# Interleaved projection loop in norm_project, and the stack loader and its semaphores moved from attend to module and build level

A Trainium2 kernel in raw Bass, reviewed for correctness before it was run.

## The reference

~~~python
import numpy as np
import jax
import jax.numpy as jnp
def _softmax(x, axis=-1):
    return jax.nn.softmax(x, axis=axis)
def _gelu(x):
    return jax.nn.gelu(x, approximate=True)
def _silu(x):
    return jax.nn.silu(x)
def _sigmoid(x):
    return jax.nn.sigmoid(x)
def _layernorm(x, axis=-1, eps=1e-05):
    m = jnp.mean(x, axis=axis, keepdims=True)
    v = jnp.var(x, axis=axis, keepdims=True)
    return (x - m) / jnp.sqrt(v + eps)
def _scatter_add(tgt, idx, src, axis=0):
    return tgt.at[idx].add(src)
def _segment_sum(src, seg, n):
    return jax.ops.segment_sum(src, seg, n)
kernel_name = 'mk_prb_d1_jaxref_r4_77c99b'
def setup_inputs(seed: int=0):
    np.random.seed(seed)
    _w = jnp.asarray
    def _L0_attn_setup():
        import jax, jax.numpy as jnp
        import numpy as np
        B, N, D = (2, 512, 256)
        H, WS = (16, 128)
        DH = D // H
        HALF = WS // 2
        key = jax.random.key(seed)
        ks = jax.random.split(key, 5)
        return {'x': jax.random.normal(ks[0], (B, N, D), dtype=jnp.float32), 'Wqkv': jax.random.normal(ks[1], (D, 3 * D), dtype=jnp.float32) * 0.02, 'bqkv': jax.random.normal(ks[2], (3 * D,), dtype=jnp.float32) * 0.02, 'Wout': jax.random.normal(ks[3], (D, D), dtype=jnp.float32) * 0.02, 'bout': jax.random.normal(ks[4], (D,), dtype=jnp.float32) * 0.02}
    _L0_attn_in = _L0_attn_setup()
    def _L0_ffn_setup():
        import jax, jax.numpy as jnp
        import numpy as np
        NEG_INF = -1e+30
        def _moe_forward(x, router_w, router_b, w1, b1, w2, b2, top_k=2):
            B, S, D = x.shape
            E = router_w.shape[1]
            logits = jnp.einsum('bsd,de->bse', x, router_w) + router_b
            top_vals, top_idx = jax.lax.top_k(logits, top_k)
            keep = jax.nn.one_hot(top_idx, E, dtype=logits.dtype).sum(-2) > 0
            sparse_logits = jnp.where(keep, logits, NEG_INF)
            gating = jax.nn.softmax(sparse_logits, axis=-1)
            xf = x.reshape(-1, D)
            gf = gating.reshape(-1, E)
            h = jax.nn.relu(jnp.einsum('td,edh->eth', xf, w1) + b1[:, None, :])
            y = jnp.einsum('eth,ehd->etd', h, w2) + b2[:, None, :]
            out = jnp.einsum('etd,te->td', y, gf)
            return out.reshape(B, S, D)
        key = jax.random.key(seed)
        ks = jax.random.split(key, 5)
        B, S, D, E, H = (2, 512, 256, 8, 1024)
        scale = 0.02
        return {'x': jax.random.normal(ks[0], (B, S, D), dtype=jnp.float32), 'router_w': jax.random.normal(ks[1], (D, E), dtype=jnp.float32) * scale, 'router_b': jnp.zeros((E,), dtype=jnp.float32), 'w1': jax.random.normal(ks[2], (E, D, H), dtype=jnp.float32) * scale, 'b1': jnp.zeros((E, H), dtype=jnp.float32), 'w2': jax.random.normal(ks[3], (E, H, D), dtype=jnp.float32) * scale, 'b2': jnp.zeros((E, D), dtype=jnp.float32)}
    _L0_ffn_in = _L0_ffn_setup()
    _d = {'L0_attn_x': _L0_attn_in['x'], 'L0_attn_Wqkv': _L0_attn_in['Wqkv'], 'L0_attn_bqkv': _L0_attn_in['bqkv'], 'L0_attn_Wout': _L0_attn_in['Wout'], 'L0_attn_bout': _L0_attn_in['bout'], 'L0_ffn_router_w': _L0_ffn_in['router_w'], 'L0_ffn_router_b': _L0_ffn_in['router_b'], 'L0_ffn_w1': _L0_ffn_in['w1'], 'L0_ffn_b1': _L0_ffn_in['b1'], 'L0_ffn_w2': _L0_ffn_in['w2'], 'L0_ffn_b2': _L0_ffn_in['b2']}
    _x0 = _d['L0_attn_x']
    _d['L0_attn_x'] = jax.random.normal(jax.random.fold_in(jax.random.key(seed), 1), (8, 512, 256), dtype=_x0.dtype)
    del _x0
    return _d
def reference(L0_attn_x, L0_attn_Wqkv, L0_attn_bqkv, L0_attn_Wout, L0_attn_bout, L0_ffn_router_w, L0_ffn_router_b, L0_ffn_w1, L0_ffn_b1, L0_ffn_w2, L0_ffn_b2):
    def _L0_attn_ref(x, Wqkv, bqkv, Wout, bout):
        import jax, jax.numpy as jnp
        import numpy as np
        B, N, D = (2, 512, 256)
        H, WS = (16, 128)
        DH = D // H
        HALF = WS // 2
        b, n, d = x.shape
        scale = DH ** (-0.5)
        qkv = x @ Wqkv + bqkv
        q, k, v = jnp.split(qkv, 3, axis=-1)
        def heads(t):
            return t.reshape(b, n, H, DH).transpose(0, 2, 1, 3)
        q, k, v = (heads(q), heads(k), heads(v))
        scores = jnp.einsum('bhid,bhjd->bhij', q, k) * scale
        idx = jnp.arange(n)
        band = jnp.abs(idx[:, None] - idx[None, :]) <= HALF
        neg = jnp.asarray(jnp.finfo(scores.dtype).min, scores.dtype)
        scores = jnp.where(band[None, None], scores, neg)
        attn = jax.nn.softmax(scores, axis=-1)
        out = jnp.einsum('bhij,bhjd->bhid', attn, v)
        out = out.transpose(0, 2, 1, 3).reshape(b, n, d)
        return out @ Wout + bout
    def _L0_ffn_ref(x, router_w, router_b, w1, b1, w2, b2):
        import jax, jax.numpy as jnp
        import numpy as np
        NEG_INF = -1e+30
        def _moe_forward(x, router_w, router_b, w1, b1, w2, b2, top_k=2):
            B, S, D = x.shape
            E = router_w.shape[1]
            logits = jnp.einsum('bsd,de->bse', x, router_w) + router_b
            top_vals, top_idx = jax.lax.top_k(logits, top_k)
            keep = jax.nn.one_hot(top_idx, E, dtype=logits.dtype).sum(-2) > 0
            sparse_logits = jnp.where(keep, logits, NEG_INF)
            gating = jax.nn.softmax(sparse_logits, axis=-1)
            xf = x.reshape(-1, D)
            gf = gating.reshape(-1, E)
            h = jax.nn.relu(jnp.einsum('td,edh->eth', xf, w1) + b1[:, None, :])
            y = jnp.einsum('eth,ehd->etd', h, w2) + b2[:, None, :]
            out = jnp.einsum('etd,te->td', y, gf)
            return out.reshape(B, S, D)
        return _moe_forward(x, router_w, router_b, w1, b1, w2, b2, top_k=2)
    x = L0_attn_x
    xn = _layernorm(x, axis=-1)
    x = x + _L0_attn_ref(xn, L0_attn_Wqkv, L0_attn_bqkv, L0_attn_Wout, L0_attn_bout) + _L0_ffn_ref(xn, L0_ffn_router_w, L0_ffn_router_b, L0_ffn_w1, L0_ffn_b1, L0_ffn_w2, L0_ffn_b2)
    return x
_drawn_inputs = setup_inputs
def setup_inputs(seed=0):
    import zlib
    import numpy as np
    out = dict(_drawn_inputs(seed))
    spreads = {'L0_ffn_router_b': (0.0, 0.303), 'L0_ffn_b1': (0.0, 0.537), 'L0_ffn_b2': (0.0, 0.1)}
    factors = {'L0_attn_Wqkv': 6.085, 'L0_attn_bqkv': 7.665, 'L0_attn_Wout': 5.009, 'L0_attn_bout': 2.933}
    for name, (base, spread) in spreads.items():
        noise = np.random.default_rng([zlib.crc32(name.encode()), seed]).standard_normal(out[name].shape)
        drawn = base * np.exp(spread * noise) if base else spread * noise
        out[name] = jnp.asarray(drawn.astype(out[name].dtype))
    for name, factor in factors.items():
        out[name] = (out[name] * factor).astype(out[name].dtype)
    return out
~~~

## The kernel before

This version passed the check below.

Parts that the change does not touch are left out, as marked.

~~~python
from contextlib import ExitStack
import concourse.bass as bass
from concourse import mybir
from concourse.alu_op_type import AluOpType as ALU
F32 = mybir.dt.float32
F32R = mybir.dt.float32r
I32 = mybir.dt.int32
U32 = mybir.dt.uint32
ACT = mybir.ActivationFunctionType
AX = mybir.AxisListType.X
P = 128
B, N, D = 8, 512, 256
T = B * N
H, DH = 16, 16
HALF = 64
E, F = 8, 1024
DC = D // P
FC = F // P
TB = N // P
NT = T // P
HC = P // DH
ROWS = 2 * P
STEPS = (2 * T + E * (ROWS - 1)) // ROWS
RING = 3
assert STEPS % RING == 0
SLOTS = STEPS * ROWS
HT = SLOTS // P
EPS = 1e-5
GP = 2
WIDE = 3 * D + 2 * E
QW = N + HALF
QK_SPLIT = 4 * 2 * DC * N
SCALE = -DH ** -0.5
FAR = 3.0e38
ds = bass.ds
class Shared:
    def __init__(self, inputs):
        self.x, self.Wqkv, self.bqkv, self.bqk_cols = (inputs[n] for n in ("x", "Wqkv", "bqkv", "bqk_cols"))
        self.Wout, self.bout = inputs["Wout"], inputs["bout"]
        self.router_w, self.router_b = inputs["router_w"], inputs["router_b"]
        self.w1, self.b1_cols, self.w2, self.b2 = (inputs[n] for n in ("w1", "b1_cols", "w2", "b2"))
START = 1
def start(eng, sems):
    for sem in sems:
        eng.sem_inc(sem, START)
def norm_project(nc, g):
    with ExitStack() as ctx:
        def sb(name, shape, dt=F32):
            return ctx.enter_context(nc.sbuf_tensor(name, shape, dt))
        by = {"sp": [], "pool": [], "v": [], "act": [], "pe": []}
        def sem(name, engine):
            by[engine].append(ctx.enter_context(nc.semaphore(name)))
            return by[engine][-1]
        ps = ctx.enter_context(nc.psum_tensor("ps_project", [P, 8, 512], F32))
        w_raw = sb("w_raw", [P, DC, 3 * D])
        w_hi = sb("w_hi", [P, DC, WIDE], F32R)
        w_lo = sb("w_lo", [P, DC, 3 * D], F32R)
        rw_raw = sb("rw_raw", [P, DC, E])
# ... lines 59 to 103 left out
        xn_rows = g.xn_dram.rearrange("(b t p) d -> b p t d", t=TB, p=P)
        def v_tiles(n):
            return ps[:, bank_v + 2 * n:bank_v + 2 * n + 2, 0:D].rearrange("p t (c d) -> p t c d", c=DC)
        with nc.Block() as block:
            @block.sync
            def _(sp):
                start(sp, by["sp"])
                sp.sem_inc(s_qkstore, 64)
                def load(b, par):
                    sp.dma_start(x[:, par], x_rows[ds(b, 1)].rearrange("b p t d -> (b p) t d")
                                 ).then_inc(s_x, 16)
# ... lines 115 to 121 left out
                with sp.Fori(0, B // 2) as pair:
                    for par in range(2):
                        b = 2 * pair + par
                        sp.wait_ge(s_x, 16 * b + 32 + START)
                        sp.sem_inc(g.tick, 1)
                        sp.wait_ge(s_xn, b + 1 + START)
                        sp.sem_inc(g.tick, 1)
                        load((b + 2) % B, par)
                        sp.wait_ge(s_xnout, 16 * b + START)
                        sp.sem_inc(g.tick, 1)
                        sp.dma_start(xn_rows[ds(b, 1)].rearrange("b p t d -> (b p) t d"),
                                     xn[:, par]).then_inc(s_xnout, 16)
                        for half in range(2):
                            m = slice(half * DC, (half + 1) * DC)
                            sp.wait_ge(s_qklo, 4 * b + DC * half + DC + START)
                            sp.sem_inc(g.tick, 1)
                            for split, of in ((g.hi_dram, qk_hi), (g.lo_dram, qk_lo)):
                                sp.dma_start(split[ds(b, 1), m].rearrange("b m p n -> (b p) m n"),
                                             of[:, par, m]).then_inc(s_qkstore, 16)
                sp.wait_ge(s_xnout, 16 * B + START)
                sp.wait_ge(s_qkstore, 64 * B + 64 + START)
# ... lines 143 to 153 left out
            def _(v):
                start(v, by["v"])
                def statistics(b, ring):
                    v.wait_ge(s_x, 16 * b + 16 + START)
                    for t in range(TB):
# ... lines 159 to 167 left out
                def inverse_root(b):
# ... lines 169 to 179 left out
                    v.scalar_tensor_tensor(out=shift[:], in0=mv[:, :, 0], scalar=-1.0, in1=rstd[:],
                                           op0=ALU.mult, op1=ALU.mult).then_inc(s_rstd, 1)
                def lo_of_tokens(b, ring):
                    for c in range(DC):
                        v.wait_ge(s_hi, 2 * b + c + 1 + START)
                        v.tensor_tensor(xt_lo[:, ring, c], ps[:, bank_t[c], :], xt_hi[:, ring, c].bitcast(F32),
                                        ALU.subtract).then_inc(s_lo, 1)
                statistics(0, 0)
                inverse_root(0)
                v.wait_ge(s_whi, 3 + START)
                v.wait_ge(s_bq, 2 + START)
                v.scalar_tensor_tensor(out=w_lo[:, :, 0:D], in0=w_raw[:, :, 0:D], scalar=SCALE,
                                       in1=w_hi[:, :, 0:D].bitcast(F32), op0=ALU.mult, op1=ALU.subtract
                                       ).then_inc(s_wlo, 1)
                v.tensor_tensor(w_lo[:, :, D:3 * D], w_raw[:, :, D:3 * D], w_hi[:, :, D:3 * D].bitcast(F32),
                                ALU.subtract).then_inc(s_wlo, 1)
                v.tensor_tensor(w_hi[:, :, 3 * D + E:WIDE], rw_raw[:], w_hi[:, :, 3 * D:3 * D + E].bitcast(F32),
                                ALU.subtract).then_inc(s_wlo, 1)
                lo_of_tokens(0, 0)
                statistics(1, 1)
                with v.Fori(0, B // 2) as pair:
                    for par in range(2):
                        b = 2 * pair + par
                        inverse_root(b + 1)
                        for m in range(2 * DC):
                            v.wait_ge(s_qkhi, 4 * b + m + 1 + START)
                            v.scalar_tensor_tensor(out=qk_lo[:, par, m].bitcast(F32R), in0=ps[:, bank_qk[m % 2], :],
                                                   scalar=b_s[:, m:m + 1], in1=qk_hi[:, par, m],
                                                   op0=ALU.add, op1=ALU.subtract).then_inc(s_qklo, 1)
                        v.wait_ge(s_xn, b + 2 + START)
                        statistics(b + 2, par)
                        lo_of_tokens(b + 1, 1 - par)
                        for n in range(2):
                            v.wait_ge(s_vhi, 2 * b + n + 1 + START)
                            v.tensor_tensor(g.v_of(b, 1, 2 * n).bitcast(F32R), v_tiles(n),
                                            g.v_of(b, 0, 2 * n), ALU.subtract).then_inc(s_vlo, 1)
                        lg_ps = ps[:, bank_v:bank_v + TB, D:D + 2 * E]
                        v.tensor_tensor(lg[:], lg_ps[:, :, E:2 * E],
                                        rb[:].unsqueeze(1).to_broadcast([P, TB, E]), ALU.add
                                        ).then_inc(s_lglo, 1)
                        v.wait_ge(s_lglo, b + 1 + START)
                        v.tensor_tensor(g.logits[:, ds(b * TB, TB), :], lg_ps[:, :, 0:E], lg[:], ALU.add
                                        ).then_inc(s_lgout, 1)
                v.wait_ge(s_lgout, B + START)
            @block.scalar
            def _(act):
                start(act, by["act"])
                def variance_root(b):
                    act.wait_ge(s_var, b + 1 + START)
                    act.activation(root[:], var[:], ACT.Sqrt).then_inc(s_root, 1)
                def hi_of_tokens(b, ring):
                    for c in range(DC):
                        act.wait_ge(s_tr, 2 * b + c + 1 + START)
                        act.activation(xt_hi[:, ring, c], ps[:, bank_t[c], :], ACT.Copy).then_inc(s_hi, 1)
                def norm(b, ring, fresh=False):
                    act.wait_ge(s_rstd, b + 1 + START)
# ... lines 236 to 239 left out
                    for t in range(TB):
                        ins = act.activation(xn[:, ring, t, :], x[:, ring, t, :], ACT.Identity,
                                             bias=shift[:, t:t + 1], scale=rstd[:, t:t + 1])
                    ins.then_inc(s_xn, 1)
                variance_root(0)
                norm(0, 0, True)
                act.wait_ge(s_w, 64 + START)
                act.activation(w_hi[:, :, 0:D], w_raw[:, :, 0:D], ACT.Copy, scale=SCALE).then_inc(s_whi, 1)
                act.activation(w_hi[:, :, D:3 * D], w_raw[:, :, D:3 * D], ACT.Copy).then_inc(s_whi, 1)
                act.activation(b_s[:, 0:DC], b_qk[:, 0:DC], ACT.Copy, scale=SCALE).then_inc(s_bq, 1)
                act.activation(b_s[:, DC:2 * DC], b_qk[:, DC:2 * DC], ACT.Copy).then_inc(s_bq, 1)
                act.activation(w_hi[:, :, 3 * D:3 * D + E], rw_raw[:], ACT.Copy).then_inc(s_whi, 1)
                hi_of_tokens(0, 0)
                variance_root(1)
                act.wait_ge(s_bq, 2 + START)
                with act.Fori(0, B // 2) as pair:
                    for par in range(2):
                        b = 2 * pair + par
                        for m in range(2 * DC):
                            act.wait_ge(s_qk, 4 * b + m + 1 + START)
                            if m == 0:
                                act.wait_ge(s_qkstore, 64 * b + START)
                                act.sem_inc(g.tick, 1)
                            act.activation(qk_hi[:, par, m].bitcast(F32R), ps[:, bank_qk[m % 2], :], ACT.Identity,
                                           bias=b_s[:, m:m + 1]).then_inc(s_qkhi, 1)
                            if m == 0:
                                norm(b + 1, 1 - par)
                        hi_of_tokens(b + 1, 1 - par)
                        variance_root(b + 2)
                        for n in range(2):
                            act.wait_ge(s_v, 2 * b + n + 1 + START)
                            act.activation(g.v_of(b, 0, 2 * n).bitcast(F32R), v_tiles(n), ACT.Copy).then_inc(s_vhi, 1)
            @block.tensor
            def _(pe):
                start(pe, by["pe"])
                pe.wait_ge(s_ident, 2 + START)
                def transpose_tokens(b, ring):
                    pe.wait_ge(s_xn, b + 1 + START)
                    for c in range(DC):
                        for t in range(TB):
                            ins = pe.transpose(ps[:, bank_t[c], t * P:(t + 1) * P],
                                               xn[:, ring, t, c * P:(c + 1) * P], g.ident[:])
                        ins.then_inc(s_tr, 1)
                transpose_tokens(0, 0)
                pe.wait_ge(s_wlo, 3 + START)
                with pe.Fori(0, B // 2) as pair:
                    for par in range(2):
                        b = 2 * pair + par
                        hi, lo = xt_hi[:, par], xt_lo[:, par]
                        pe.wait_ge(s_lo, 2 * b + 2 + START)
                        for m in range(4):
                            pe.wait_ge(s_qklo, 4 * b + max(m - 1, 0) + START)
                            n = 0
                            for c in range(DC):
                                for w, xx in ((w_hi, hi), (w_hi, lo), (w_lo, hi)):
                                    ins = pe.matmul(ps[:, bank_qk[m % 2], :], w[:, c, m * P:(m + 1) * P],
                                                    xx[:, c, :], start=(n == 0), stop=(n == 5))
                                    n += 1
                            ins.then_inc(s_qk, 1)
                        transpose_tokens(b + 1, 1 - par)
                        pe.wait_ge(s_vlo, 2 * b + START)
                        pe.wait_ge(s_lgout, b + START)
                        for t in range(TB):
                            n = 0
                            for c in range(DC):
                                for xx, w, end in ((hi, w_hi, WIDE), (hi, w_lo, 3 * D), (lo, w_hi, WIDE)):
                                    ins = pe.matmul(ps[:, bank_v + t, 0:end - 2 * D], xx[:, c, t * P:(t + 1) * P],
                                                    w[:, c, 2 * D:end], start=(n == 0), stop=(n == 5),
                                                    skip_group_check=True)
                                    n += 1
                            if t % 2:
                                ins.then_inc(s_v, 1)
def route(nc, g):
    with ExitStack() as ctx:
        def sb(name, shape, dt=F32):
            return ctx.enter_context(nc.sbuf_tensor(name, shape, dt))
        by = {"sp": [], "pool": [], "v": [], "act": [], "pe": []}
        def sem(name, engine):
            by[engine].append(ctx.enter_context(nc.semaphore(name)))
            return by[engine][-1]
        ps = ctx.enter_context(nc.psum_tensor("ps_route", [P, 4, 512], F32))
        before = sb("before", [P, P])
        ones = sb("ones", [P, P])
# ... lines 323 to 360 left out
        with nc.Block() as block:
# ... lines 362 to 385 left out
            def _(v):
# ... lines 387 to 394 left out
                for n in range(2):
# ... lines 396 to 406 left out
                    if n == 0:
                        v.scalar_tensor_tensor(out=rest[:], in0=pick[:, 0], scalar=-FAR, in1=left,
                                               op0=ALU.mult, op1=ALU.add).then_inc(s_v, 1)
                        v.wait_ge(s_v, 6 + START)
                v.tensor_tensor(ratio[:], top[:, 1, :], top[:, 0, :], ALU.subtract).then_inc(s_gap, 1)
                v.tensor_tensor(both[:], pick[:, 0], pick[:, 1], ALU.add).then_inc(s_pick, 1)
                v.wait_ge(s_exp, 1 + START)
# ... lines 414 to 437 left out
                v.wait_ge(s_v, 19 + START)
                v.tensor_tensor(first_row[:], steps_end[:], steps[:], ALU.subtract).then_inc(s_v, 1)
                v.wait_ge(s_v, 20 + START)
                v.tensor_scalar(first_row[:], first_row[:], float(ROWS), None, ALU.mult)
                v.tensor_tensor(through[:], through[:], count[:], ALU.subtract).then_inc(s_v, 1)
                v.wait_ge(s_v, 21 + START)
                v.tensor_tensor(earlier[:], in_tile[:], through[:].rearrange("p e t -> p t e"), ALU.add).then_inc(s_v, 1)
# ... lines 445 to 482 left out
def attend(nc, g):
    with ExitStack() as ctx:
        def sb(name, shape, dt=F32):
            return ctx.enter_context(nc.sbuf_tensor(name, shape, dt))
        by = {"sp": [], "pool": [], "v": [], "act": [], "pe": []}
        def sem(name, engine):
            by[engine].append(ctx.enter_context(nc.semaphore(name)))
            return by[engine][-1]
        W = 2 * P
        SPAN = 3 * W + P
        ps = ctx.enter_context(nc.psum_tensor("ps_attend", [P, 8, 512], F32))
        wo_hi = sb("wo_hi", [P, DC, D], F32R)
        wo_lo = sb("wo_lo", [P, DC, D], F32R)
        b_o = sb("b_o", [P, D])
        b_v = sb("b_v", [P, DC])
        band = sb("band", [P, W])
        edge = sb("edge", [P, P])
        late = sb("late", [P, P])
        v_m = sb("v_m", [P, 2, 2, TB, P], F32R)
        q_st, k_st = g.q_st, g.k_st
        q_heads = q_st[:, HALF:HALF + 4 * GP * QW].rearrange("p (r a h n) -> p r a h n", r=2, a=GP, h=2)[:, :, :, :, 0:N]
        spare = g.spare
        wt = g.pool[:, spare:spare + 2 * SPAN].rearrange("p (r w) -> p r w", r=2)
        wo_raw = g.pool[:, spare + 2 * SPAN:spare + 2 * SPAN + DC * D].rearrange("p (c d) -> p c d", c=DC)
        xb = g.pool[:, spare + 2 * SPAN + DC * D:spare + 2 * SPAN + DC * D + TB * D].rearrange(
            "p (t d) -> p t d", t=TB)
        low = sb("low", [P, 2, TB])
        total = sb("total", [P, DC, TB, HC])
        inv_s = sb("inv_s", [P, TB, HC])
        inv = sb("inv", [P, TB, HC, DH])
        inv_t = sb("inv_t", [P, N])
        pt = sb("pt", [P, 2, 2, SPAN], F32R)
        a_hi = sb("a_hi", [P, DC, N], F32R)
        a_lo = sb("a_lo", [P, DC, N], F32R)
        entry = sb("entry_b", [P, 2 * TB, 2])
        entry_at = sb("entry_at_b", [P, 2 * TB], U32)
        s_in = sem("s_in", "sp")
        s_const = sem("s_const", "pool")
        s_wohi = sem("s_wohi", "act")
        s_wolo = sem("s_wolo", "v")
        s_xb = sem("s_xb", "sp")
        s_out = sem("s_out", "sp")
        s_wload = sem("s_wload", "sp")
        s_stack = [sem("s_stack0", "sp"), sem("s_stack1", "sp")]
        s_bias = sem("s_bias", "pe")
        s_bo = sem("s_bo", "v")
        s_vz = sem("s_vz", "pool")
        s_vm = sem("s_vm", "pool")
        s_s = sem("s_s", "pe")
        s_low = sem("s_low", "v")
        s_exp = sem("s_exp3", "act")
        s_t = sem("s_t", "pe")
        s_phi = sem("s_phi", "act")
        s_plo = sem("s_plo", "v")
        s_pv = sem("s_pv", "pe")
        s_rec = sem("s_rec", "v")
        s_invt = sem("s_invt", "pe")
        s_inv = sem("s_inv", "v")
        s_invs = sem("s_invs", "act")
        s_a = sem("s_a", "v")
        s_ahi = sem("s_ahi", "act")
        s_alo = sem("s_alo", "v")
        s_proj = sem("s_proj", "pe")
        s_done = sem("s_done", "v")
        s_biased = sem("s_biased", "pool")
        s_entry = sem("s_entry", "pool")
        s_rows = sem("s_rows", "sp")
        s_sent = ctx.enter_context(nc.semaphore("s_sent"))
        bank_s, bank_t, bank_o, bank_m = ((0, 1), (2, 3)), (4, 5), 6, 7
        heads = DC * HC
        STACK = 12 * 16
        x_rows = g.x.rearrange("b (t p) d -> b p t d", p=P)
        out_rows = g.out.rearrange("b (t p) d -> b p t d", p=P)
        def at_tile(i):
            return slice(W * i, W * i + (P if i == TB - 1 else W))
        hi_rows = g.hi_dram.rearrange("b (w c) (a h r) n -> b w c h r a n", w=2, h=2, r=DH)
        lo_rows = g.lo_dram.rearrange("b (w c) (a h r) n -> b w c h r a n", w=2, h=2, r=DH)
        GROUPS = heads // (2 * GP)
        def each_batch(eng, batch):
            batch(0, True, False)
            with eng.Fori(1, B - 1) as b:
                batch(b, False, False)
            batch(B - 1, False, True)
        with nc.Block() as block:
            @block.sync
            def _(sp):
                start(sp, by["sp"])
                sp.dma_start(wo_raw, g.Wout.rearrange("(c p) n -> p c n", p=P)).then_inc(s_in, 16)
                sp.dma_start(b_o[:], g.bout.partition_broadcast(P)).then_inc(s_in, 16)
                sp.dma_start(b_v[:], g.bqkv[2 * D:3 * D].rearrange("(c p) -> p c", p=P),
                             allow_slow_non_contiguous=True).then_inc(s_in, 16)
                def load_stack(b, n):
                    src, c = (b, n * 2 * GP // HC) if n < GROUPS else (b + 1, 0)
                    a, ring = n * GP % (HC // 2), n % 2
                    for h in range(2):
                        for at, q, k in ((0, hi_rows, hi_rows), (1, hi_rows, lo_rows), (2, lo_rows, hi_rows)):
                            rows = slice(h * HALF + at * DH, h * HALF + (at + 1) * DH)
                            sp.dma_start(q_heads[rows, ring, :, h].bitcast(F32),
                                         q[ds(src, 1), 0, c, h, :, a:a + GP].rearrange("b r a n -> (b r) a n")
                                         ).then_inc(s_stack[ring], 16)
                            sp.dma_start(k_st[rows, ring].bitcast(F32),
                                         k[ds(src, 1), 1, c, h, :, a:a + GP].rearrange("b r a n -> (b r) a n")
                                         ).then_inc(s_stack[ring], 16)
                def next_stack(b, n):
                    sp.wait_ge(s_s, heads * b + 2 * GP * (n - 1) + START)
                    sp.sem_inc(g.tick, 1)
                    load_stack(b, n)
                load_stack(0, 0)
                load_stack(0, 1)
                def batch(b, first, last=False):
                    next_stack(b, 2)
                    if not first:
                        sp.wait_ge(s_done, 2 * b + START)
                        sp.sem_inc(g.tick, 1)
                        sp.dma_start(out_rows[ds(b - 1, 1)].rearrange("b p t d -> (b p) t d"), xb
                                     ).then_inc(s_out, 16)
                        sp.wait_ge(s_out, 16 * b + START)
                        sp.sem_inc(g.tick, 1)
                    sp.dma_start(xb, x_rows[ds(b, 1)].rearrange("b p t d -> (b p) t d")).then_inc(s_xb, 16)
                    next_stack(b, 3)
                    if not first:
# ... lines 604 to 610 left out
                    if last:
# ... lines 612 to 614 left out
                        for half in range(2):
                            m = slice(half * FC // 2, (half + 1) * FC // 2)
                            sp.wait_ge(s_vm, heads * b + HC * (half + 1) + START)
                            sp.dma_start(g.w2_of(b - 1)[:, m],
                                         g.w2[ds(b - 1, 1)].rearrange("e (m p) d -> (e p) m d", p=P)[:, m]
                                         ).then_inc(s_wload, 16)
                        sp.wait_ge(s_done, 2 * b + 2 + START)
                        sp.dma_start(out_rows[ds(b, 1)].rearrange("b p t d -> (b p) t d"), xb).then_inc(s_out, 16)
                    else:
                        next_stack(b, 4)
# ... lines 625 to 633 left out
            def _(pool):
# ... lines 635 to 649 left out
                pool.wait_ge(s_vz, 6 + START)
                pool.tensor_copy(edge[HALF:P, :], late[HALF:P, :]).then_inc(s_const, 1)
                pool.wait_ge(s_const, 2 + START)
                for ring in range(2):
                    pool.memset(v_m[:, ring].bitcast(F32), 0.0).then_inc(s_const, 1)
                pool.wait_ge(s_const, 4 + START)
                def copy_entries(b, first):
# ... lines 657 to 665 left out
                    pool.sem_inc(g.tick, 1)
                def send(at):
                    pool.indirect_dma_start(
                        g.table_dram, bass.IndirectOffsetOnAxis(ap=entry_at[:, at:at + 1], axis=0),
                        entry[:, at, :], None, bounds_check=SLOTS - 1, oob_is_err=False).then_inc(s_sent, 16)
                def batch(b, first, last):
                    for n in range(heads):
# ... lines 673 to 696 left out
            def _(v):
# ... lines 698 to 714 left out
                def lo_of_weights(b, k, h):
# ... lines 716 to 718 left out
                    v.tensor_tensor(lo[:, f:l], ps[:, bank_t[h], 0:l - f], hi[:, f:l].bitcast(F32),
                                    ALU.subtract).then_inc(s_plo, 1)
                def invert(b, c):
                    u = 2 * b + c
                    v.wait_ge(s_exp, heads * b + HC * (c + 1) + START)
                    v.reciprocal(inv_s[:], total[:, c]).then_inc(s_rec, 1)
                    v.wait_ge(s_rec, u + 1 + START)
                    v.tensor_copy(inv[:], inv_s[:].unsqueeze(3).to_broadcast([P, TB, HC, DH])).then_inc(s_inv, 1)
                def normalise(u):
                    v.wait_ge(s_pv, HC * (u + 1) + START)
                    v.wait_ge(s_invs, u + 1 + START)
                    v.tensor_tensor(inv_t[:], ps[:, bank_o, :], inv_t[:], ALU.mult).then_inc(s_a, 1)
                def lo_of_output(u, c):
                    v.wait_ge(s_ahi, u + 1 + START)
                    v.tensor_tensor(a_lo[:, c], inv_t[:], a_hi[:, c].bitcast(F32), ALU.subtract).then_inc(s_alo, 1)
                def add_projected(b, h, bank=bank_m):
                    v.wait_ge(s_biased, b + 1 + START)
# ... lines 736 to 768 left out
            def _(act):
# ... lines 770 to 781 left out
                def hi_of_weights(b, k, fresh):
# ... lines 783 to 785 left out
                    for h in range(2):
                        act.wait_ge(s_t, 2 * m + h + 1 + START)
                        f, l = h * 512, min(SPAN, h * 512 + 512)
                        act.activation(pt[:, k % 2, 0, f:l], ps[:, bank_t[h], 0:l - f], ACT.Copy).then_inc(s_phi, 1)
                def inverse_out(u, fresh):
                    act.wait_ge(s_invt, u + 1 + START)
                    if not fresh:
                        act.wait_ge(s_alo, u + START)
                    act.activation(inv_t[:, HALF:N], ps[:, bank_m, 0:N - HALF], ACT.Copy)
                    act.activation(inv_t[:, 0:HALF], ps[:, bank_m, N - HALF:N], ACT.Copy).then_inc(s_invs, 1)
                def hi_of_output(u, c, fresh):
                    act.wait_ge(s_a, u + 1 + START)
                    if not fresh:
                        act.wait_ge(s_proj, u - c + START)
                    act.activation(a_hi[:, c], inv_t[:], ACT.Copy).then_inc(s_ahi, 1)
                exponentials(0, 0, 0)
                exponentials(0, 0, 1)
                exponentials(0, 1, 0)
                def batch(b, first, last):
                    for n in range(heads):
# ... lines 806 to 812 left out
                        if first and n == 2:
                            act.wait_ge(s_in, 48 + START)
                            act.activation(wo_hi[:], wo_raw, ACT.Copy).then_inc(s_wohi, 1)
                        if not (last and n + 2 >= heads):
                            exponentials(b, n + 2, 0)
                each_batch(act, batch)
                inverse_out(2 * B - 1, False)
                hi_of_output(2 * B - 1, DC - 1, False)
            @block.tensor
            def _(pe):
                start(pe, by["pe"])
                def scores(b, k, fresh=False):
                    m, ring = heads * b + k, k % 2
                    group, a, h = k // (2 * GP), k // 2 % GP, k % 2
                    if k % (2 * GP) == 0:
                        pe.wait_ge(s_stack[group % 2], STACK * (GROUPS // 2 * b + group // 2 + 1) + START)
                    if not fresh:
                        pe.wait_ge(s_low, 2 * m - 2 + START)
                    at = (2 * GP * (group % 2) + 2 * a + h) * QW
                    q = q_st[:, at:at + QW + HALF]
                    kk = k_st[:, group % 2, a]
                    for i in range(TB - 1):
                        pe.matmul(ps[:, bank_s[ring][i // 2], W * (i % 2):W * (i % 2) + W],
                                  q[:, P * (i + 1):P * (i + 2)], kk[:, P * i:P * i + W], start=True, stop=True)
                    out = ps[:, bank_s[ring][1], W:W + P]
                    pe.matmul(out, q[:, N:N + P], kk[:, N - P:N], start=True, stop=False)
                    pe.matmul(out, q[:, 0:P], kk[:, 0:P], start=False, stop=True).then_inc(s_s, 1)
                def transposes(b, k, fresh):
                    m, ring = heads * b + k, k % 2
                    pe.wait_ge(s_exp, m + 1 + START)
                    order = (2 * W + P, 3 * W, 0, P, W, W + P, 2 * W)
# ... lines 844 to 910 left out
def experts(nc, g):
    with ExitStack() as ctx:
        def sb(name, shape, dt=F32):
            return ctx.enter_context(nc.sbuf_tensor(name, shape, dt))
        by = {"sp": [], "pool": [], "v": [], "act": [], "pe": []}
        def sem(name, engine):
            by[engine].append(ctx.enter_context(nc.semaphore(name)))
            return by[engine][-1]
        def dma_sem(name):
            return ctx.enter_context(nc.semaphore(name))
        ps = ctx.enter_context(nc.psum_tensor("ps_experts", [P, 8, 512], F32))
# ... lines 922 to 962 left out
        FG, MG = F // 2, FC // 2
# ... lines 964 to 966 left out
        with nc.Block() as block:
# ... lines 968 to 979 left out
            def _(pool):
                start(pool, by["pool"])
                def gather(s, row_step, ring):
                    pool.tensor_copy(index[:, ring], g.rows[:, ds(2 * row_step, 2), 0].bitcast(U32)).then_inc(s_idx, 1)
                    pool.wait_ge(s_idx, s + 1 + START)
                    pool.sem_inc(g.tick, 1)
# ... lines 986 to 995 left out
                with pool.Fori(0, STEPS // RING) as trip:
                    for turn in range(RING):
# ... lines 998 to 1003 left out
                        gather(s + 2, (s + 2) % STEPS, (turn + 2) % RING)
                        pool.tensor_copy(target[:], g.rows[:, ds(2 * s, 2), 0].bitcast(U32)).then_inc(s_target, 1)
                        pool.wait_ge(s_target, s + 1 + START)
                        pool.sem_inc(g.tick, 1)
# ... lines 1008 to 1020 left out
            def _(v):
                start(v, by["v"])
                def lo_of_w1(s, e, n):
                    v.wait_ge(s_w1hi, 2 * s + n + 1 + START)
                    cols = slice(n * FG, (n + 1) * FG)
                    v.tensor_tensor(w1_lo[:, :, cols], g.w1_of(e)[:, :, cols], w1_hi[:, :, cols].bitcast(F32),
                                    ALU.subtract).then_inc(s_w1lo, 1)
                def lo_of_w2(s, e, n):
                    v.wait_ge(s_w2hi, 2 * s + n + 1 + START)
                    m = slice(n * MG, (n + 1) * MG)
                    v.tensor_tensor(w2_lo[:, m], g.w2_of(e)[:, m], w2_hi[:, m].bitcast(F32),
                                    ALU.subtract).then_inc(s_w2lo, 1)
                def lo_of_rows(s):
                    v.wait_ge(s_xhi, s + 1 + START)
                    v.tensor_tensor(xt_lo[:].rearrange("p c n -> p (c n)"), ps[:, bank_t, :],
                                    xt_hi[:].rearrange("p c n -> p (c n)").bitcast(F32),
                                    ALU.subtract).then_inc(s_xlo, 1)
                def hidden(s, n):
                    v.wait_ge(s_hid, 4 * s + n + 1 + START)
                    v.tensor_copy(h_hi[:, 2 * n:2 * n + 2], hid[:, n % 2]).then_inc(s_hhi, 1)
                    v.wait_ge(s_hhi, 4 * s + n + 1 + START)
                    v.tensor_tensor(h_lo[:, 2 * n:2 * n + 2], hid[:, n % 2],
                                    h_hi[:, 2 * n:2 * n + 2].bitcast(F32), ALU.subtract).then_inc(s_h, 1)
                for ring in range(RING):
                    v.memset(xg[:, ring], 0.0).then_inc(s_xz, 1)
# ... lines 1046 to 1075 left out
            def _(act):
                start(act, by["act"])
                def hi_of_w1(e, n):
                    cols = slice(n * FG, (n + 1) * FG)
                    act.activation(w1_hi[:, :, cols], g.w1_of(e)[:, :, cols], ACT.Copy).then_inc(s_w1hi, 1)
                def hi_of_w2(e, n):
                    m = slice(n * MG, (n + 1) * MG)
                    act.activation(w2_hi[:, m], g.w2_of(e)[:, m], ACT.Copy).then_inc(s_w2hi, 1)
                def hi_of_rows(s):
                    act.wait_ge(s_tr, s + 1 + START)
# ... lines 1086 to 1088 left out
                def hidden(s, e, n):
                    act.wait_ge(s_l1, 4 * s + n + 1 + START)
                    act.sem_inc(g.tick, 1)
                    act.wait_ge(s_h, (4 * s + n - 1 if n > 1 else 4 * s) + START)
                    act.sem_inc(g.tick, 1)
                    for j in range(2):
# ... lines 1095 to 1172 left out
def build(nc, g):
    with ExitStack() as ctx:
        def sb(name, shape, dt=F32):
            return ctx.enter_context(nc.sbuf_tensor(name, shape, dt))
        g.xn_dram = nc.dram_tensor("xn_rows", (T, D), F32).ap()
        g.hi_dram = nc.dram_tensor("qk_hi", (B, 2 * DC, P, N), F32).ap()
        g.lo_dram = nc.dram_tensor("qk_lo", (B, 2 * DC, P, N), F32).ap()
        g.table_dram = nc.dram_tensor("table", (SLOTS, 2), F32).ap()
# ... lines 1181 to 1188 left out
        g.logits = g.pool[:, QK_SPLIT:QK_SPLIT + NT * E].rearrange("p (t e) -> p t e", e=E)
        g.rows = sb("rows", [P, HT, 2])
        g.step_expert = sb("step_expert", [P, STEPS], I32)
        per_chunk = per_batch // DC
        def v_chunk(b, c):
            return g.pool[:, ds(b * per_batch + start + c * per_chunk, per_chunk)].rearrange("p (h d) -> p h d", d=P)
        def v_of(b, split, t):
            return g.pool[:, ds(b * per_batch + start, per_batch)].rearrange(
                "p (c s t d) -> p s t c d", c=DC, s=2, t=TB)[:, split, t:t + 2]
        def w1_of(e):
            return g.pool[:, ds(e * per_expert, DC * F)].rearrange("p (c f) -> p c f", c=DC)
        def w2_of(e):
            return g.pool[:, ds(e * per_expert + DC * F, FC * D)].rearrange("p (m d) -> p m d", m=FC)
        g.v_of, g.v_chunk, g.w1_of, g.w2_of = v_of, v_chunk, w1_of, w2_of
        g.tick = ctx.enter_context(nc.semaphore("tick"))
        with ExitStack() as front:
            g.q_st = front.enter_context(nc.sbuf_tensor("q_st", [P, 4 * GP * QW + HALF], F32R))
            g.k_st = front.enter_context(nc.sbuf_tensor("k_st", [P, 2, GP, N], F32R))
            norm_project(nc, g)
            route(nc, g)
            attend(nc, g)
        experts(nc, g)
def lay_out(inputs):
    import numpy as np
    arrays = {name.split("_", 2)[2]: np.ascontiguousarray(a) for name, a in inputs.items()}
    arrays["bqk_cols"] = np.ascontiguousarray(arrays["bqkv"][:2 * D].reshape(2 * DC, P).T)
    arrays["b1_cols"] = np.ascontiguousarray(arrays["b1"].reshape(E * FC, P).T)
    return arrays
def kernel(**inputs):
    import concourse.bacc as bacc
# ... lines 1219 to 1221 left out
    g = Shared({
        name: nc.dram_tensor(f"in_{name}", a.shape, mybir.dt.from_np(a.dtype), kind="ExternalInput").ap()
        for name, a in arrays.items()})
    g.out = nc.dram_tensor("out", (B, N, D), F32, kind="ExternalOutput").ap()
# ... lines 1226 to 1229 left out
~~~

## The change

The projection loop of `norm_project` now runs one q/k chunk and one v tile per turn of `m`, so that ScalarE and VectorE evacuate v, take statistics and split tokens while TensorE is still multiplying. The loader of the q/k head stacks becomes a module-level function `load_stack(sp, g, b, n)`. Its views (`q_heads`, `hi_rows`, `lo_rows`) and its semaphores `s_stack` live on `g`, so stack loads no longer belong to the attention phase alone. `GROUPS` and `STACK` become module constants.

~~~diff
--- before.py
+++ after.py
@@ -26,8 +26,10 @@
 SLOTS = STEPS * ROWS
 HT = SLOTS // P
 EPS = 1e-5
 GP = 2
+GROUPS = H // (2 * GP)
+STACK = 12 * 16
 WIDE = 3 * D + 2 * E
 QW = N + HALF
 QK_SPLIT = 4 * 2 * DC * N
 SCALE = -DH ** -0.5
@@ -42,8 +44,21 @@
 START = 1
 def start(eng, sems):
     for sem in sems:
         eng.sem_inc(sem, START)
+def load_stack(sp, g, b, n):
+    q_st, k_st = g.q_heads, g.k_st
+    src, c = (b, n * 2 * GP // HC) if n < GROUPS else (b + 1, 0)
+    a, ring = n * GP % (HC // 2), n % 2
+    for h in range(2):
+        for at, q, k in ((0, g.hi_rows, g.hi_rows), (1, g.hi_rows, g.lo_rows), (2, g.lo_rows, g.hi_rows)):
+            rows = slice(h * HALF + at * DH, h * HALF + (at + 1) * DH)
+            sp.dma_start(q_st[rows, ring, :, h].bitcast(F32),
+                         q[ds(src, 1), 0, c, h, :, a:a + GP].rearrange("b r a n -> (b r) a n")
+                         ).then_inc(g.s_stack[ring], 16)
+            sp.dma_start(k_st[rows, ring].bitcast(F32),
+                         k[ds(src, 1), 1, c, h, :, a:a + GP].rearrange("b r a n -> (b r) a n")
+                         ).then_inc(g.s_stack[ring], 16)
 def norm_project(nc, g):
     with ExitStack() as ctx:
         def sb(name, shape, dt=F32):
             return ctx.enter_context(nc.sbuf_tensor(name, shape, dt))
@@ -201,19 +216,22 @@
                     for par in range(2):
                         b = 2 * pair + par
                         inverse_root(b + 1)
                         for m in range(2 * DC):
+                            if m == DC:
+                                v.wait_ge(s_xn, b + 2 + START)
+                                statistics(b + 2, par)
+                            if m == 2 * DC - 1:
+                                lo_of_tokens(b + 1, 1 - par)
                             v.wait_ge(s_qkhi, 4 * b + m + 1 + START)
                             v.scalar_tensor_tensor(out=qk_lo[:, par, m].bitcast(F32R), in0=ps[:, bank_qk[m % 2], :],
                                                    scalar=b_s[:, m:m + 1], in1=qk_hi[:, par, m],
                                                    op0=ALU.add, op1=ALU.subtract).then_inc(s_qklo, 1)
-                        v.wait_ge(s_xn, b + 2 + START)
-                        statistics(b + 2, par)
-                        lo_of_tokens(b + 1, 1 - par)
-                        for n in range(2):
-                            v.wait_ge(s_vhi, 2 * b + n + 1 + START)
-                            v.tensor_tensor(g.v_of(b, 1, 2 * n).bitcast(F32R), v_tiles(n),
-                                            g.v_of(b, 0, 2 * n), ALU.subtract).then_inc(s_vlo, 1)
+                            if m % 2:
+                                n = m // 2
+                                v.wait_ge(s_vhi, 2 * b + n + 1 + START)
+                                v.tensor_tensor(g.v_of(b, 1, 2 * n).bitcast(F32R), v_tiles(n),
+                                                g.v_of(b, 0, 2 * n), ALU.subtract).then_inc(s_vlo, 1)
                         lg_ps = ps[:, bank_v:bank_v + TB, D:D + 2 * E]
                         v.tensor_tensor(lg[:], lg_ps[:, :, E:2 * E],
                                         rb[:].unsqueeze(1).to_broadcast([P, TB, E]), ALU.add
                                         ).then_inc(s_lglo, 1)
@@ -263,13 +281,16 @@
                             act.activation(qk_hi[:, par, m].bitcast(F32R), ps[:, bank_qk[m % 2], :], ACT.Identity,
                                            bias=b_s[:, m:m + 1]).then_inc(s_qkhi, 1)
                             if m == 0:
                                 norm(b + 1, 1 - par)
-                        hi_of_tokens(b + 1, 1 - par)
+                            if m % 2:
+                                n = m // 2
+                                act.wait_ge(s_v, 2 * b + n + 1 + START)
+                                act.activation(g.v_of(b, 0, 2 * n).bitcast(F32R), v_tiles(n), ACT.Copy
+                                               ).then_inc(s_vhi, 1)
+                            if m == DC:
+                                hi_of_tokens(b + 1, 1 - par)
                         variance_root(b + 2)
-                        for n in range(2):
-                            act.wait_ge(s_v, 2 * b + n + 1 + START)
-                            act.activation(g.v_of(b, 0, 2 * n).bitcast(F32R), v_tiles(n), ACT.Copy).then_inc(s_vhi, 1)
             @block.tensor
             def _(pe):
                 start(pe, by["pe"])
                 pe.wait_ge(s_ident, 2 + START)
@@ -295,20 +316,21 @@
                                     ins = pe.matmul(ps[:, bank_qk[m % 2], :], w[:, c, m * P:(m + 1) * P],
                                                     xx[:, c, :], start=(n == 0), stop=(n == 5))
                                     n += 1
                             ins.then_inc(s_qk, 1)
-                        transpose_tokens(b + 1, 1 - par)
-                        pe.wait_ge(s_vlo, 2 * b + START)
-                        pe.wait_ge(s_lgout, b + START)
-                        for t in range(TB):
+                            if m == DC:
+                                transpose_tokens(b + 1, 1 - par)
+                            if m == 0:
+                                pe.wait_ge(s_vlo, 2 * b + START)
+                                pe.wait_ge(s_lgout, b + START)
                             n = 0
                             for c in range(DC):
                                 for xx, w, end in ((hi, w_hi, WIDE), (hi, w_lo, 3 * D), (lo, w_hi, WIDE)):
-                                    ins = pe.matmul(ps[:, bank_v + t, 0:end - 2 * D], xx[:, c, t * P:(t + 1) * P],
+                                    ins = pe.matmul(ps[:, bank_v + m, 0:end - 2 * D], xx[:, c, m * P:(m + 1) * P],
                                                     w[:, c, 2 * D:end], start=(n == 0), stop=(n == 5),
                                                     skip_group_check=True)
                                     n += 1
-                            if t % 2:
+                            if m % 2:
                                 ins.then_inc(s_v, 1)
 def route(nc, g):
     with ExitStack() as ctx:
         def sb(name, shape, dt=F32):
@@ -499,9 +521,8 @@
         edge = sb("edge", [P, P])
         late = sb("late", [P, P])
         v_m = sb("v_m", [P, 2, 2, TB, P], F32R)
         q_st, k_st = g.q_st, g.k_st
-        q_heads = q_st[:, HALF:HALF + 4 * GP * QW].rearrange("p (r a h n) -> p r a h n", r=2, a=GP, h=2)[:, :, :, :, 0:N]
         spare = g.spare
         wt = g.pool[:, spare:spare + 2 * SPAN].rearrange("p (r w) -> p r w", r=2)
         wo_raw = g.pool[:, spare + 2 * SPAN:spare + 2 * SPAN + DC * D].rearrange("p (c d) -> p c d", c=DC)
         xb = g.pool[:, spare + 2 * SPAN + DC * D:spare + 2 * SPAN + DC * D + TB * D].rearrange(
@@ -522,9 +543,8 @@
         s_wolo = sem("s_wolo", "v")
         s_xb = sem("s_xb", "sp")
         s_out = sem("s_out", "sp")
         s_wload = sem("s_wload", "sp")
-        s_stack = [sem("s_stack0", "sp"), sem("s_stack1", "sp")]
         s_bias = sem("s_bias", "pe")
         s_bo = sem("s_bo", "v")
         s_vz = sem("s_vz", "pool")
         s_vm = sem("s_vm", "pool")
@@ -549,16 +569,12 @@
         s_rows = sem("s_rows", "sp")
         s_sent = ctx.enter_context(nc.semaphore("s_sent"))
         bank_s, bank_t, bank_o, bank_m = ((0, 1), (2, 3)), (4, 5), 6, 7
         heads = DC * HC
-        STACK = 12 * 16
         x_rows = g.x.rearrange("b (t p) d -> b p t d", p=P)
         out_rows = g.out.rearrange("b (t p) d -> b p t d", p=P)
         def at_tile(i):
             return slice(W * i, W * i + (P if i == TB - 1 else W))
-        hi_rows = g.hi_dram.rearrange("b (w c) (a h r) n -> b w c h r a n", w=2, h=2, r=DH)
-        lo_rows = g.lo_dram.rearrange("b (w c) (a h r) n -> b w c h r a n", w=2, h=2, r=DH)
-        GROUPS = heads // (2 * GP)
         def each_batch(eng, batch):
             batch(0, True, False)
             with eng.Fori(1, B - 1) as b:
                 batch(b, False, False)
@@ -570,26 +586,12 @@
                 sp.dma_start(wo_raw, g.Wout.rearrange("(c p) n -> p c n", p=P)).then_inc(s_in, 16)
                 sp.dma_start(b_o[:], g.bout.partition_broadcast(P)).then_inc(s_in, 16)
                 sp.dma_start(b_v[:], g.bqkv[2 * D:3 * D].rearrange("(c p) -> p c", p=P),
                              allow_slow_non_contiguous=True).then_inc(s_in, 16)
-                def load_stack(b, n):
-                    src, c = (b, n * 2 * GP // HC) if n < GROUPS else (b + 1, 0)
-                    a, ring = n * GP % (HC // 2), n % 2
-                    for h in range(2):
-                        for at, q, k in ((0, hi_rows, hi_rows), (1, hi_rows, lo_rows), (2, lo_rows, hi_rows)):
-                            rows = slice(h * HALF + at * DH, h * HALF + (at + 1) * DH)
-                            sp.dma_start(q_heads[rows, ring, :, h].bitcast(F32),
-                                         q[ds(src, 1), 0, c, h, :, a:a + GP].rearrange("b r a n -> (b r) a n")
-                                         ).then_inc(s_stack[ring], 16)
-                            sp.dma_start(k_st[rows, ring].bitcast(F32),
-                                         k[ds(src, 1), 1, c, h, :, a:a + GP].rearrange("b r a n -> (b r) a n")
-                                         ).then_inc(s_stack[ring], 16)
                 def next_stack(b, n):
                     sp.wait_ge(s_s, heads * b + 2 * GP * (n - 1) + START)
                     sp.sem_inc(g.tick, 1)
-                    load_stack(b, n)
-                load_stack(0, 0)
-                load_stack(0, 1)
+                    load_stack(sp, g, b, n)
                 def batch(b, first, last=False):
                     next_stack(b, 2)
                     if not first:
                         sp.wait_ge(s_done, 2 * b + START)
@@ -824,9 +826,9 @@
                 def scores(b, k, fresh=False):
                     m, ring = heads * b + k, k % 2
                     group, a, h = k // (2 * GP), k // 2 % GP, k % 2
                     if k % (2 * GP) == 0:
-                        pe.wait_ge(s_stack[group % 2], STACK * (GROUPS // 2 * b + group // 2 + 1) + START)
+                        pe.wait_ge(g.s_stack[group % 2], STACK * (GROUPS // 2 * b + group // 2 + 1) + START)
                     if not fresh:
                         pe.wait_ge(s_low, 2 * m - 2 + START)
                     at = (2 * GP * (group % 2) + 2 * a + h) * QW
                     q = q_st[:, at:at + QW + HALF]
@@ -1200,10 +1202,14 @@
         def w2_of(e):
             return g.pool[:, ds(e * per_expert + DC * F, FC * D)].rearrange("p (m d) -> p m d", m=FC)
         g.v_of, g.v_chunk, g.w1_of, g.w2_of = v_of, v_chunk, w1_of, w2_of
         g.tick = ctx.enter_context(nc.semaphore("tick"))
+        g.s_stack = [ctx.enter_context(nc.semaphore(f"s_stack{ring}")) for ring in range(2)]
+        g.hi_rows = g.hi_dram.rearrange("b (w c) (a h r) n -> b w c h r a n", w=2, h=2, r=DH)
+        g.lo_rows = g.lo_dram.rearrange("b (w c) (a h r) n -> b w c h r a n", w=2, h=2, r=DH)
         with ExitStack() as front:
             g.q_st = front.enter_context(nc.sbuf_tensor("q_st", [P, 4 * GP * QW + HALF], F32R))
+            g.q_heads = g.q_st[:, HALF:HALF + 4 * GP * QW].rearrange("p (r a h n) -> p r a h n", r=2, a=GP, h=2)[:, :, :, :, 0:N]
             g.k_st = front.enter_context(nc.sbuf_tensor("k_st", [P, 2, GP, N], F32R))
             norm_project(nc, g)
             route(nc, g)
             attend(nc, g)
~~~

## The check

The check is the build for the chip, then a run in the instruction-level simulator with its race detector on. The run must end, and the outputs must be finite and agree with the reference within bounds. The ways it can end:

A. it passes
B. a data race: two accesses to the same memory (SBUF, PSUM or DRAM) that nothing orders, a PSUM bank conflict among them
C. a semaphore race: a wait that different increments can meet, or an increment or clear that is not ordered with a wait and can change what the wait sees
D. deadlock or hang: instructions wait on each other for ever, whether the build finds the cycle, the simulator stops, or the run times out
E. NaN or inf turns up in an output or on the way
F. wrong values: finite, but they differ from the reference by more than the check allows
G. a read of memory that was never written or still holds another tile's data, or an access out of bounds
H. the build refuses the kernel: no space, an operand or instruction that the hardware rules do not allow, or a check of the builder such as low-precision accumulation
I. the chip stops the program with an error

## The review, before the run

**q/k banks in `norm_project`.** TensorE waits `s_qklo >= 4*b + max(m-1, 0) + START` before it writes `bank_qk[m % 2]`. That means VectorE has finished chunk m-2. VectorE reads a chunk only after `s_qkhi`, so ScalarE has left the bank by then. Safe.

**v banks.** Turn m writes bank `bank_v + m`, and `s_v` rises after m = 1 and m = 3. ScalarE reads banks 0-1 while TensorE goes on to bank 2. The Trainium skill's page "PSUM — Partial Sum Buffer" asks for separation by bank and quadrant, and these are different banks. VectorE follows on `s_vhi`. The logits read over all four banks comes after `s_vhi` reaches 2b+2. The next batch's first v matmul waits on `s_vlo >= 2*b` and `s_lgout >= b`. Safe.

**`bank_t`, `xt_hi`, `xt_lo`.** `transpose_tokens(b + 1)` now runs at m = 2. The earlier reads of `bank_t` ended before `s_lo >= 2*b + 2`, which TensorE waited on at the top of the batch. The other ring of `xt_hi` and `xt_lo` was last read by batch b-1's matmuls. Those precede the transposes in TensorE's program order, so `s_tr` covers them. Safe.

**Cycle check inside one batch.**
- VectorE m = 1 needs `s_vhi` 2b+1, which needs TensorE m = 1, which needs only the previous batch's results.
- VectorE m = 2 needs `s_xn` b+2, from ScalarE's `norm` at m = 0.
- TensorE m = 2 needs `s_qklo` 4b+1, and m = 3 needs 4b+2. Both come from earlier VectorE turns.
- `lo_of_tokens` at m = 3 needs `s_hi`, from ScalarE m = 2, which needs the transposes at TensorE m = 2.
- `variance_root(b + 2)` needs `s_var`, produced at VectorE m = 2.

No cycle. `shift` and `rstd` stay protected by the retained `s_xn` wait before the next `inverse_root`. Increment counts per batch are unchanged: four `s_qk`, two `s_v`, two `s_vhi`, two `s_vlo`.

**Stack constants and views.** `GROUPS = H // (2 * GP)` is 4, equal to the old `heads // (2 * GP)`. `STACK` is 192: two halves, three splits, one q and one k DMA per ring, 16 each, with 12 DMAs into one semaphore. The address expressions are unchanged.

**`s_stack`, the place that deserves the least trust.** The old `attend` issued `load_stack(0, 0)` and `load_stack(0, 1)` on the sync engine before `batch`. Both lines are deleted. No hunk adds them to `norm_project`, `route` or `attend`. The hunk offsets add up from one hunk to the next, so no edit that changes the number of lines is hidden between them. The only remaining call is in `next_stack`: `load_stack(sp, g, b, n)`.

Its first use is `next_stack(b, 2)` with b = 0. That waits `s_s >= heads*0 + 2*GP*(2-1) + START`, which is 5. TensorE gives `s_s` its START of 1, then one per head's scores, so four heads must be scored first.

TensorE's `scores(0, 0)` waits `g.s_stack[0] >= STACK * (0 + 0 + 1) + START`, which is 193. Nothing has raised `s_stack[0]`, so it stands at 0. Sync waits for TensorE and TensorE waits for sync.

There is a second shortfall. The old semaphores were made with `sem(..., "sp")`, so `start(sp, by["sp"])` gave each its START. The new ones come straight from `nc.semaphore` in `build`, and no engine adds START. With both first loads restored, ring 0 would reach 192 against a wait for 193. The next increment for that ring again sits behind `s_s >= 5`.

**Could something else come first?** No stale read of `q_st` or `k_st` happens, because the wait blocks ahead of the matmuls. `norm_project` and the unchanged `route` run to their ends. A leftover local use of `q_heads` or `s_stack` in unshown lines would be a build error. The shown uses are all converted.

Chances: A 2%, B 2%, C 2%, D 89%, E 0.5%, F 1%, G 1%, H 2%, I 0.5%.

Forecast: D

## The result

The version deadlocked.

~~~text
DeadlockException: Deadlock detected!
simulate(): machine quiescent with 57 timeline(s) still parked — deadlock:
  core 0 I-1039: parked on SemWait { wait: SyncWait { sync_type: semaphore, id: 148, ant_name: Some("s_s"), wait_mode: sem_ge_imm, wait_value: Some(5), wait_reg: None }, receive_overhead_ns: 0 }
  core 0 I-1373: parked on SemWait { wait: SyncWait { sync_type: semaphore, id: 154, ant_name: Some("s_pv"), wait_mode: sem_ge_imm, wait_value: Some(2), wait_reg: None }, receive_overhead_ns: 8 }
  core 0 I-1826: parked on SemWait { wait: SyncWait { sync_type: semaphore, id: 148, ant_name: Some("s_s"), wait_mode: sem_ge_imm, wait_value: Some(2), wait_reg: None }, receive_overhead_ns: 7 }
  core 0 I-1827: parked on DeviceAcquire { device: Engine { engine: DVE, component: WAIT_STAGE }, role: OTHER, parts: DeviceParts { mask: 65535, mode: 0 } }
  core 0 I-1828: parked on DeviceAcquire { device: Engine { engine: DVE, component: WAIT_STAGE }, role: OTHER, parts: DeviceParts { mask: 65535, mode: 0 } }
  core 0 I-1829: parked on DeviceAcquire { device: Engine { engine: DVE, component: WAIT_STAGE }, role: OTHER, parts: DeviceParts { mask: 65535, mode: 0 } }
  core 0 I-1831: parked on DeviceAcquire { device: Engine { engine: DVE, component: WAIT_STAGE }, role: OTHER, parts: DeviceParts { mask: 65535, mode: 0 } }
  core 0 I-1832: parked on DeviceAcquire { device: Engine { engine: DVE, component: WAIT_STAGE }, role: OTHER, parts: DeviceParts { mask: 65535, mode: 0 } }
  core 0 I-1833: parked on DeviceAcquire { device: Engine { engine: DVE, component: ISSUE_QUEUE }, role: OTHER, parts: DeviceParts { mask: 65535, mode: 0 } }
  core 0 I-2638: parked on DeviceAcquire { device: Engine { engine: Activation, component: WAIT_STAGE }, role: OTHER, parts: DeviceParts { mask: 65535, mode: 0 } }
  core 0 I-2638: parked on SemWait { wait: SyncWait { sync_type: semaphore, id: 149, ant_name: Some("s_low"), wait_mode: sem_ge_imm, wait_value: Some(2), wait_reg: None }, receive_overhead_ns: 8 }
  core 0 I-2639: parked on DeviceAcquire { device: Engine { engine: Activation, component: WAIT_STAGE }, role: OTHER, parts: DeviceParts { mask: 65535, mode: 0 } }
  core 0 I-2641: parked on DeviceAcquire { device: Engine { engine: Activation, component: WAIT_STAGE }, role: OTHER, parts: DeviceParts { mask: 65535, mode: 0 } }
  core 0 I-2642: parked on DeviceAcquire { device: Engine { engine: Activation, component: WAIT_STAGE }, role: OTHER, parts: DeviceParts { mask: 65535, mode: 0 } }
[cut]
~~~

## Why

The fault lies in two lines deleted from `attend`'s sync block and in the way `s_stack` was recreated. The old block ran `load_stack(0, 0)` and `load_stack(0, 1)` before `batch`. The change removes both calls, and no hunk adds them anywhere else. The only caller shown is `load_stack(sp, g, b, n)` inside `next_stack`.

**Order on the sync engine.** `batch` begins with `next_stack(b, 2)`. It first waits for `s_s` to reach `heads * b + 2 * GP * (n - 1) + START`. With b = 0, n = 2, GP = 2 and START = 1, the value is 5. The loads come only after that wait.

**Order on TensorE.** `scores` with k = 0 first waits for `g.s_stack[0]` to reach `STACK * (GROUPS // 2 * b + group // 2 + 1) + START`, which is 192 + 1 = 193. Its matmuls follow, and the last one carries `.then_inc(s_s, 1)`.

So sync holds the loads behind `s_s`, and TensorE holds `s_s` behind the loads. START puts `s_s` at 1, and four scored heads are needed to bring it to 5. No load has raised `s_stack[0]`.

The message agrees. I-1039 is parked on `s_s` with value 5, the value computed for `next_stack(0, 2)`. I-1826 is parked on `s_s` with value 2, which is START plus one head, so `s_s` never passed 1. Parked VectorE entries follow it in the list. I-2638 waits for `s_low` to reach 2, and VectorE produces `s_low`. I-1373 waits for `s_pv` to reach 2, and TensorE produces `s_pv`. No visible line shows TensorE parked on `s_stack`; the list is cut. That half of the cycle comes from the code.

**A second shortfall in the same place.** The old semaphores came from `sem("s_stack0", "sp")`, so `start(sp, by["sp"])` gave each its 1. The new ones are made by `nc.semaphore` in `build` and belong to no `by` list. With the first loads restored but no START, ring 0 would stop at 192 against 193. Its next load would still sit behind `s_s >= 5`, so the kernel would deadlock again (not run).

**Smallest repair, not run.** In `attend`'s sync block, before `batch` is run, add:

~~~python
start(sp, g.s_stack)
load_stack(sp, g, 0, 0)
load_stack(sp, g, 0, 1)
~~~

The two calls break the cycle, because TensorE's first wait on each ring no longer depends on `s_s`. The `start` line makes the count 193. Both are needed. Together they remove the two shortfalls found here, and the waits keep guarding the same data. In `attend` the loads still follow `norm_project`'s wait `sp.wait_ge(s_qkstore, 64 * B + 64 + START)`, as before. Issuing them before that wait, inside `norm_project`, would need its own ordering against the stores to `hi_dram` and `lo_dram`.

**What has nothing to do with it.** The module constants keep their values, 4 and 192. The moved views are the same expressions. The interleaved loop in `norm_project` did not stop the run, since sync passed that phase's last wait and reached `attend`.

**Not settled.** Outputs were never compared, so no run shows that the interleaved loop gives right values. Whether anything later in `attend` or in `experts` would fail after the repair is also unknown.

## On a chip

The same program would hang on a chip, because each of the two engines waits for an increment that the other issues only after its own wait. This rests on the code, and on the Trainium skill's page "Debugging Trainium Hangs", which lists unsatisfiable semaphore waits among the causes of a kernel hang.

## The review in hindsight

The review was right in both cause and letter. The deciding step was to look for where the deleted calls had gone: "No hunk adds them to `norm_project`, `route` or `attend`." It then evaluated both waits with numbers, 5 on `s_s` and 193 on `s_stack[0]`. The first is the value the tool printed for I-1039.

It also checked the hunk offsets, so that an edit that changes the number of lines, hidden between hunks, could be excluded. Left-out old lines cannot supply the loads either: a leftover `s_stack` in `attend` would name a variable that no longer exists, which the review noted as a build error, and a leftover `load_stack(b, n)` would call the new function with two arguments too few.

Its second finding, the lost START, is sound by arithmetic. This run cannot confirm it, because the missing loads already block TensorE.

Its cycle check of `norm_project` agrees with the run as far as the run goes, since sync got past that phase.

## What to carry to other kernels

When a helper moves from one phase to a wider scope, list every call the old scope made and find each one in the new code, above all the first calls that fill a ring before its steady loop begins. When a semaphore moves, look for whatever gave it its starting value, here membership in a list that `start` walks, and recompute the first wait on it. Evaluate the first wait on both engines of a load and consume pair: if each needs increments that come only after the other's first wait, neither can pass. Here the cause was a ring that was never primed.
